# A change to a kernel

A Trainium2 kernel in raw Bass. Each change is traced through the code before it is run; then its result is given, and at the end why.

## The inputs

The reference program's inputs, by name, type and shape:

~~~text
x: float32 [64, 128, 256]
adj: float32 [64, 128, 128]
L0_gnn_Wv: float32 [256, 256]
L0_gnn_bv: float32 [256]
L0_gnn_aw: float32 [512, 1]
L0_gnn_ab: float32 [1]
L0_gnn_Wk: float32 [3, 256, 256]
L0_gnn_bk: float32 [3, 256]
L1_gnn_Wp: float32 [8, 256, 32]
L1_gnn_bp: float32 [8, 32]
L1_gnn_C: float32 [8, 32, 32]
L2_gnn_W_qk: float32 [128, 256]
L2_gnn_W_v: float32 [256, 256]
L3_gnn_W1: float32 [256, 256]
L3_gnn_b1: float32 [256]
L3_gnn_W2: float32 [256, 256]
L3_gnn_b2: float32 [256]
L3_gnn_W3: float32 [256, 256]
L3_gnn_b3: float32 [256]
~~~

## The kernel

This version passes the check below. Parts that the changes do not touch are left out, as marked.

~~~python
from contextlib import ExitStack
import concourse.bass as bass
from concourse import mybir
F32 = mybir.dt.float32
F32R = mybir.dt.float32r
ALU = mybir.AluOpType
ACT = mybir.ActivationFunctionType
AX_X = mybir.AxisListType.X
P = 128
B = 64
D = 256
C = D // P
G = 4
GROUPS = B // G
PAIRS = G // 2
H = 8
DH = D // H
QH = P // DH
E = 64
QK = 2 * E
EPS = 1e-5
TINY = 1e-12
SLOPE = 0.2
W_Y2, Y2W = 0, D + 2
W_Z = W_Y2 + C * Y2W
W_H = W_Z + C * D
W_P = W_H + C * D
W_QKV, QKVW = W_P + C * D, D + QK
W_S1 = W_QKV + C * QKVW
W_END = W_S1 + C * D
class Turn:
    def __init__(self, engine, group):
        self.engine, self.group, self.known = engine, group, {}
    def wait(self, semaphore, each, k=None):
        k = each if k is None else k
        if isinstance(self.group, int):
            value = self.group * each + k
            if value > 0:
                self.engine.wait_ge(semaphore, value)
            return
        if (each, k) not in self.known:
            self.known[each, k] = self.engine.snap(self.group * each + k)
        self.engine.wait_ge(semaphore, self.known[each, k])
def build(nc, x, xT, aT, wraw, wvT, awc, bvc, ab, bk, bpc, cT, b1c, b2c, w23, b3, out):
    with ExitStack() as ctx:
        def sb(name, shape, dt=F32):
            return ctx.enter_context(nc.sbuf_tensor(name, shape, dt))
        def sem(name):
            return ctx.enter_context(nc.semaphore(name))
# ... lines 50 to 57 left out
        z_const = sb("z_const", [P, 1])
        bk_row = sb("bk_row", [1, 3, D])
        row_raw = sb("row_raw", [1, D])
        row = sb("row", [2, D], F32R)
# ... lines 62 to 68 left out
        ident = sb("ident", [P, P])
        ones = sb("ones", [P, P])
        ones_r = sb("ones_r", [2, P], F32R)
# ... lines 72 to 76 left out
        xa_hi = sb("xa_hi", [P, C, G, P], F32R)
        xa_lo = sb("xa_lo", [P, C, G, P], F32R)
        adj_a = sb("adj_a", [P, G, P])
        y2 = sb("y2", [P, G, Y2W])
        zsum = sb("zsum", [P, G, P])
        zrelu = sb("zrelu", [P, G, P])
        zexp = sb("zexp", [P, G, P])
        alpha = sb("alpha", [P, G, P])
        rsum = sb("rsum", [P, G])
        rrec = sb("rrec", [P, G])
        trans = sb("trans", [P, G, P])
        zed = sb("zed", [P, G, D])
        ya = sb("ya", [P, G, D])
        x1 = sb("x1", [P, G, D])
# ... lines 91 to 94 left out
        xc_t = sb("xc_t", [P, C, G, P])
        attn = sb("attn", [P, PAIRS, QH, C, 2, P])
        x2 = sb("x2", [P, G, D])
        x2_kept = sb("x2_kept", [P, G, D])
        x3 = sb("x3", [P, G, D])
        adj_b = sb("adj_b", [P, G, P])
        x2_hi = sb("x2_hi", [P, C, G, P], F32R)
# ... lines 102 to 104 left out
        wsum = sb("wsum", [P, G])
        wmax = sb("wmax", [G, 1])
        wbias = sb("wbias", [G, 1])
        wexp = sb("wexp", [G, P])
        wden = sb("wden", [G, 1])
        wrec = sb("wrec", [G, 1])
        wnorm = sb("wnorm", [G, P])
        wcol = sb("wcol", [P, G])
        yb = sb("yb", [P, G, D])
        x3b = sb("x3b", [P, G, D])
        x3_hi = sb("x3_hi", [P, C, G, P], F32R)
# ... lines 116 to 125 left out
        ve = [sb(f"ve{n}", [P, G]) for n in range(4)]
        rs = [sb(f"rs{n}", [P, G]) for n in range(4)]
        ps = ctx.enter_context(nc.psum_tensor("ps", [P, 8, 512], F32))
        def bank(n):
            return ps[:, n, :]
        def half(n, j):
            return ps[:, n, j * D:(j + 1) * D]
        def quarter(n, b):
            return ps[:, n, b * P:(b + 1) * P]
        w_loaded = sem("w_loaded")
        c_zeroed = sem("c_zeroed")
        c_loaded = sem("c_loaded")
        consts = sem("consts")
        ident_ready = sem("ident_ready")
        seed_ready = sem("seed_ready")
        wva_mm = sem("wva_mm")
        wva_sb = sem("wva_sb")
        zb_sb = sem("zb_sb")
        z_const_ready = sem("z_const_ready")
# ... lines 145 to 159 left out
        si_mm = sem("si_mm")
        zsum_ready = sem("zsum_ready")
        zrelu_ready = sem("zrelu_ready")
        zexp_ready = sem("zexp_ready")
        alpha_ready = sem("alpha_ready")
        rsum_mm = sem("rsum_mm")
        rsum_ready = sem("rsum_ready")
        rrec_ready = sem("rrec_ready")
        rt_mm = sem("rt_mm")
        trans_ready = sem("trans_ready")
        xw0_mm = sem("xw0_mm")
        zed_mm = sem("zed_mm")
        zed_ready = sem("zed_ready")
        h_mm = sem("h_mm")
        x1t_mm = sem("x1t_mm")
        x1_hi_ready = sem("x1_hi_ready")
        x1_lo_ready = sem("x1_lo_ready")
# ... lines 177 to 183 left out
        score_ready = sem("score_ready")
        attn_ready = sem("attn_ready")
        xh_mm = sem("xh_mm")
        x2t_mm = sem("x2t_mm")
        x2_hi_ready = sem("x2_hi_ready")
        x2_lo_ready = sem("x2_lo_ready")
        x2_kept_ready = sem("x2_kept_ready")
# ... lines 191 to 193 left out
        qak_ready = sem("qak_ready")
# ... lines 195 to 202 left out
        wcol_ready = sem("wcol_ready")
        x3b_ready = sem("x3b_ready")
        x3t_mm = sem("x3t_mm")
# ... lines 206 to 218 left out
        y_ready = [sem(f"ln{n}_in_ready") for n in range(4)]
# ... lines 220 to 222 left out
        rs_ready = [sem(f"ln{n}_rs_ready") for n in range(4)]
        x_ready = [sem(f"ln{n}_out_ready") for n in range(4)]
        plain_loads = [(w_raw[:, 0:W_Y2 + C * Y2W].rearrange("p (c w) -> p c w", c=C)[:, :, 0:D],
                        wraw[:, 0:C * D].rearrange("p (c w) -> p c w", c=C)),
# ... lines 227 to 230 left out
        W_LOADS = 16 * len(plain_loads)
        CONSTS = 5
# ... lines 233 to 236 left out
        def _(sp):
            for dst, src in plain_loads:
                sp.dma_start(dst, src).then_inc(w_loaded, 16)
            sp.wait_ge(c_zeroed, 1)
            for h in range(H):
                r = DH * (h % QH)
                sp.dma_start(c_t[r:r + DH, h // QH, r:r + DH], cT[h]).then_inc(c_loaded, 16)
            sp.wait_ge(row_lo_ready, 1)
            sp.dma_start(row[1:2].bitcast(F32), row_lo[:].bitcast(F32)).then_inc(row_moved, 16)
            def load_xt(g):
                t = Turn(sp, g)
                t.wait(xa_lo_ready, 1, 0)
                sp.dma_start(xa_t[:], xT[g]).then_inc(xt_loaded, 16)
            def load_x(g):
                t = Turn(sp, g)
                t.wait(y_ready[0], 2, 0)
                sp.dma_start(xa[:], x_dram[g]).then_inc(x_loaded, 16)
            def load_adj_a(g):
                t = Turn(sp, g)
                t.wait(score_ready, 4, 0)
                sp.dma_start(adj_a[:], aT[g]).then_inc(adj_a_loaded, 16)
            def load_adj_b(g):
                t = Turn(sp, g)
                t.wait(o_mm, 2, 0)
                sp.dma_start(adj_b[:], aT[g]).then_inc(adj_b_loaded, 16)
            def store(g):
                t = Turn(sp, g)
                t.wait(x_ready[3], 1)
                sp.dma_start(out_dram[g], x4[:]).then_inc(stored, 16)
            def body(g, more=True, b=True, c=True):
                if more:
                    load_xt(g + 1)
                    load_x(g + 1)
                if c:
                    store(g - 2)
                if b:
                    load_adj_b(g - 1)
                if more:
                    load_adj_a(g + 1)
            load_xt(0)
            load_x(0)
            load_adj_a(0)
            body(0, b=False, c=False)
            body(1, c=False)
            body(2)
            with sp.Fori(3, GROUPS - 1) as g:
# ... lines 283 to 288 left out
        def _(pe):
            def product(dst, left, right, start, stop):
                pe.matmul(dst, left[1], right[0], start=start, stop=False, skip_group_check=True)
                pe.matmul(dst, left[0], right[1], start=False, stop=False, skip_group_check=True)
                return pe.matmul(dst, left[0], right[0], start=False, stop=stop, skip_group_check=True)
            def weights(at, width, c):
                a = at + c * width
                return w_hi[:, a:a + width], w_lo[:, a:a + width]
            def split(hi, lo, c, b):
                return hi[:, c, b, :], lo[:, c, b, :]
            def rows_times(dst, hi, lo, b, at, width, start, stop):
                for c in range(C):
                    mm = product(dst, split(hi, lo, c, b), weights(at, width, c),
                                 start and c == 0, stop and c == C - 1)
                return mm
            def turn_rows(src, first, done):
                for c in range(C):
                    for b in range(G):
                        mm = pe.transpose(quarter(first + c, b), src[:, b, c * P:(c + 1) * P], ident[:])
                    mm.then_inc(done, 1)
            def a_y2(t, p):
                t.wait(xa_hi_ready, 1)
                t.wait(xa_lo_ready, 1)
                t.wait(y_ready[1], 2, 0)
                for b in (2 * p, 2 * p + 1):
                    mm = rows_times(ps[:, b, 0:Y2W], xa_hi, xa_lo, b, W_Y2, Y2W, True, True)
                mm.then_inc(y2_mm, 1)
            def a_xw1(t, b):
                t.wait(y2_ready, 2)
                rows_times(half(2 + b // 2, b % 2), xa_hi, xa_lo, b, W_Z, D, b % 2 == 0, False)
            def a_si(t):
                t.wait(y2_ready, 2)
                for b in range(G):
                    mm = pe.transpose(quarter(0, b), y2[:, b, D + 1:D + 2].broadcast_to([P, P]), ident[:])
                mm.then_inc(si_mm, 1)
            def a_rsum(t):
                t.wait(alpha_ready, 1)
                for b in range(G):
                    mm = pe.matmul(ps[:, 1, b:b + 1], alpha[:, b, :], ones[:, 0:1], start=True, stop=True)
                mm.then_inc(rsum_mm, 1)
            def a_rt(t):
                t.wait(rrec_ready, 1)
                for b in range(G):
                    mm = pe.transpose(quarter(1, b), rrec[:, b:b + 1].broadcast_to([P, P]), ident[:])
                mm.then_inc(rt_mm, 1)
            def a_xw0(t, p):
                if p == 0:
                    t.wait(zsum_ready, 1)
                else:
                    t.wait(trans_ready, 1)
                for j in range(2):
                    pe.matmul(half(p, j), ones_r[:], row[:], start=(j == 0), stop=False, skip_group_check=True)
                    mm = rows_times(half(p, j), xa_hi, xa_lo, 2 * p + j, W_H, D, False, False)
                if p:
                    mm.then_inc(xw0_mm, 1)
            def a_ty2(t):
                t.wait(trans_ready, 1)
                for b in range(G):
                    mm = pe.matmul(half(2 + b // 2, b % 2), trans[:, b, :], y2[:, b, 0:D],
                                   start=False, stop=True, skip_group_check=True)
                    if b % 2:
                        mm.then_inc(zed_mm, 1)
            def a_tz(t):
                for p in range(PAIRS):
                    t.wait(zed_ready, 2, p + 1)
                    for j in range(2):
                        b = 2 * p + j
                        mm = pe.matmul(half(p, j), trans[:, b, :], zed[:, b, :],
                                       start=False, stop=True, skip_group_check=True)
                    mm.then_inc(h_mm, 1)
            def a_x1t(t):
                t.wait(x_ready[0], 1)
                turn_rows(x1, 2, x1t_mm)
            def a_xpt(t):
                t.wait(x1_hi_ready, 2)
                t.wait(x1_lo_ready, 2)
                for m in range(C):
                    for c in range(C):
                        w = W_P + c * D + m * P
                        mm = product(bank(m), (w_hi[:, w:w + P], w_lo[:, w:w + P]),
                                     (x1_hi[:, c], x1_lo[:, c]), c == 0, c == C - 1)
                    mm.then_inc(xpt_mm, 1)
            def a_xp(t):
                t.wait(xpt_ready, 2)
                for b in range(G):
                    for c in range(C):
                        mm = pe.transpose(ps[:, 2 + b // 2, (b % 2) * D + c * P:][:, 0:P],
                                          xp_t[:, c, b, :], ident[:])
                    if b % 2:
                        mm.then_inc(xp_mm, 1)
            def a_xct(t):
                t.wait(xpt_ready, 2)
                for c in range(C):
                    pe.matmul(bank(c), c_t[:, c, :], xp_t[:, c], start=True, stop=True).then_inc(xct_mm, 1)
            def a_scores(t, p, k):
                if p == 0:
                    t.wait(xct_ready, 2)
                    t.wait(xp_ready, 2)
                else:
                    t.wait(score_ready, 4, k + 1)
                for c in range(C):
                    for j in range(2):
                        for q in (2 * k, 2 * k + 1):
                            rows_q = slice(DH * q, DH * q + DH)
                            mm = pe.matmul(ps[:, q, (2 * c + j) * P:(2 * c + j + 1) * P],
                                           xp_t[rows_q, c, 2 * p + j, :], xc_t[rows_q, c, 2 * p + j, :],
                                           start=True, stop=True)
                mm.then_inc(score_mm, 1)
            def a_xh(t, b):
                p, j = b // 2, b % 2
                t.wait(attn_ready, 4, 2 * p + 2)
                if b == 0:
                    t.wait(score_ready, 4)
                for h in range(H):
                    mm = pe.matmul(ps[:, p, j * D + h * DH:j * D + (h + 1) * DH],
                                   attn[:, p, h % QH, h // QH, j, :],
                                   xp[:, b, h * DH:(h + 1) * DH], start=True, stop=True)
                if j:
                    mm.then_inc(xh_mm, 1)
            def b_x2t(t, bank_free):
                t.wait(x_ready[1], 1)
                if bank_free:
                    bank_free.wait(h2_ready, 2)
                turn_rows(x2, 4, x2t_mm)
            def b_qkv(t, b, bank_free):
                t.wait(x2_hi_ready, 2)
                t.wait(x2_lo_ready, 2)
                if b >= 2 and bank_free:
                    bank_free.wait(y_ready[3], 2)
                rows_times(ps[:, 4 + b, 0:QKVW], x2_hi, x2_lo, b, W_QKV, QKVW, True, True).then_inc(qkv_mm, 1)
            def c_ak(t):
                t.wait(qk_ready, 1)
                t.wait(adj_b_loaded, 16)
                for b in range(G):
                    mm = pe.matmul(ps[:, 4 + b, QKVW:QKVW + E], adj_b[:, b, :], qk[:, b, E:QK],
                                   start=True, stop=True)
                mm.then_inc(ak_mm, 1)
            def c_wt(t):
                t.wait(wsum_ready, 1)
                pe.matmul(ps[0:G, 4, D:D + P], wsum[:], ident[:], start=True, stop=True).then_inc(wt_mm, 1)
            def c_wcol(t):
                t.wait(wnorm_ready, 1)
                pe.matmul(ps[:, 5, D:D + G], wnorm[:], ident[0:G, 0:G], start=True, stop=True)\
                  .then_inc(wcol_mm, 1)
            def c_x3t(t):
                t.wait(x_ready[2], 1)
                turn_rows(x3, 4, x3t_mm)
            def c_s1(t):
                for c in range(C):
                    t.wait(x3_hi_ready, 2, c + 1)
                    t.wait(x3_lo_ready, 2, c + 1)
                    for b in range(G):
                        mm = product(half(6 + b // 2, b % 2), split(x3_hi, x3_lo, c, b), weights(W_S1, D, c),
                                     c == 0 and b % 2 == 0, c == C - 1)
                        if c == C - 1 and b % 2:
                            mm.then_inc(s1_mm, 1)
            def gcn_turn(t, s, s_ready, done):
                for p in range(PAIRS):
                    t.wait(s_ready, 2, p + 1)
                    for c in range(C):
                        for b in (2 * p, 2 * p + 1):
                            mm = pe.matmul(quarter(4 + c, b), s[:, b, c * P:(c + 1) * P], adj_b[:, b, :],
                                           start=True, stop=True)
                        if p == PAIRS - 1:
                            mm.then_inc(done, 1)
            def c_s2(t):
                for c in range(C):
                    t.wait(h1_ready, 2, c + 1)
                    for b in range(G):
                        mm = pe.matmul(half(6 + b // 2, b % 2), h1_t[:, c, b, :], w_23[:, 0, c, :],
                                       start=(c == 0 and b % 2 == 0), stop=(c == C - 1), skip_group_check=True)
                        if c == C - 1 and b % 2:
                            mm.then_inc(s2_mm, 1)
            def c_s3(t, b):
                t.wait(h2_ready, 2)
                for c in range(C):
                    mm = pe.matmul(half(6 + b // 2, b % 2), h2_t[:, c, b, :], w_23[:, 1, c, :],
                                   start=(c == 0), stop=(c == C - 1))
                if b % 2:
                    mm.then_inc(s3_mm, 1)
            def c_out(t, p):
                t.wait(s3_ready, 2, p + 1)
                for b in (2 * p, 2 * p + 1):
                    mm = pe.matmul(half(6 + p, b % 2), adj_b[:, b, :], s3[:, b, :], start=True, stop=True)
                mm.then_inc(o_mm, 1)
            pe.wait_ge(w_loaded, W_LOADS)
            for m in range(C):
                for c in range(C):
                    mm = pe.matmul(ps[:, 0, 2 * m:2 * m + 2], wv_t[:, c, m * P:(m + 1) * P], aw_c[:, :, c],
                                   start=(c == 0), stop=(c == C - 1))
            for c in range(C):
                mm = pe.matmul(ps[:, 1, 0:2], bv_c[:, c:c + 1].broadcast_to([P, P]), aw_c[:, :, c],
                               start=(c == 0), stop=(c == C - 1))
            mm.then_inc(wva_mm, 1)
            pe.wait_ge(w_hi_ready, 2)
            pe.wait_ge(w_lo_ready, 2)
            pe.wait_ge(consts, CONSTS)
            pe.wait_ge(ident_ready, 1)
            pe.wait_ge(row_moved, 16)
            pe.wait_ge(c_loaded, 16 * H)
            def body(g, a=True, b=True, c=True):
                a, b, c = (Turn(pe, g - n) if on else None for n, on in enumerate((a, b, c)))
                if a:
                    a_y2(a, 0)
                if c:
                    c_ak(c)
                if a:
                    a_y2(a, 1)
                if c:
                    c_wt(c)
                if a:
                    a_si(a)
                    a_xw1(a, 0)
                    a_xw1(a, 1)
                if c:
                    c_wcol(c)
                if a:
                    a_xw0(a, 0)
                    a_xw1(a, 2)
                    a_rsum(a)
                    a_xw1(a, 3)
                    a_rt(a)
                    a_xw0(a, 1)
                    a_ty2(a)
                if c:
                    c_x3t(c)
                if a:
                    a_tz(a)
                if c:
                    c_s1(c)
                    gcn_turn(c, s1, s1_ready, h1_mm)
                if a:
                    a_x1t(a)
                if c:
                    c_s2(c)
                if a:
                    a_xpt(a)
                if c:
                    gcn_turn(c, s2, s2_ready, h2_mm)
                if a:
                    a_xct(a)
                    a_xp(a)
                if b:
                    b_x2t(b, c)
                for n in range(4):
                    if a:
                        a_scores(a, n // 2, n % 2)
                    if c:
                        c_s3(c, n)
                if a:
                    a_xh(a, 0)
# ... lines 540 to 563 left out
        def _(act):
# ... lines 565 to 570 left out
            act.wait_ge(row_sum, 2)
            act.activation(row[0:1], row_raw[:], copy).then_inc(row_hi_ready, 1)
            def hi_part(dst, src_bank, mm, ready, t):
                for c in range(C):
                    t.wait(mm, 2, c + 1)
                    act.activation(dst[:, c], bank(src_bank + c), copy).then_inc(ready, 1)
            def out_of_psum(dst, src_bank, mm, ready, t):
                for p in range(PAIRS):
                    t.wait(mm, 2, p + 1)
                    act.activation(dst[:, 2 * p:2 * p + 2, :], bank(src_bank + p), copy).then_inc(ready, 1)
            def relu_of(dst, bias, mm, ready, t):
                for c in range(C):
                    t.wait(mm, 2, c + 1)
                    act.activation(dst[:, c], bank(4 + c), ACT.Relu, bias=bias[:, c:c + 1]).then_inc(ready, 1)
            def tanh(t, p, k):
                q = slice(2 * k, 2 * k + 2)
                t.wait(score_ready, 4, 2 * p + k + 1)
                act.activation(attn[:, p, q], attn[:, p, q], ACT.Tanh).then_inc(attn_ready, 1)
            def psum_pair(dst, src_bank, mm, ready, t, p):
                t.wait(mm, 2, p + 1)
                act.activation(dst[:, 2 * p:2 * p + 2, :], bank(src_bank + p), copy).then_inc(ready, 1)
            def body(g, a=True, b=True, c=True):
                a, b, c = (Turn(act, g - n) if on else None for n, on in enumerate((a, b, c)))
                if a:
                    for p in range(PAIRS):
                        a.wait(y2_mm, 2, p + 1)
                        act.activation(y2[:, 2 * p:2 * p + 2, :], ps[:, 2 * p:2 * p + 2, 0:Y2W], copy)\
                           .then_inc(y2_ready, 1)
                if c:
                    c.wait(wbias_ready, 1)
                    act.activation(wexp[:], ps[0:G, 4, D:D + P], exp, bias=wbias[:], scale=E ** -0.5,
                                   accum_out=wden[:]).then_inc(wexp_ready, 1)
                if a:
                    a.wait(zrelu_ready, 1)
                    act.activation(zexp[:], zrelu[:], exp).then_inc(zexp_ready, 1)
                    out_of_psum(zed, 2, zed_mm, zed_ready, a)
                if c:
                    hi_part(x3_hi, 4, x3t_mm, x3_hi_ready, c)
                    out_of_psum(s1, 6, s1_mm, s1_ready, c)
                    relu_of(h1_t, b1_c, h1_mm, h1_ready, c)
                if a:
                    hi_part(x1_hi, 2, x1t_mm, x1_hi_ready, a)
                if c:
                    out_of_psum(s2, 6, s2_mm, s2_ready, c)
                if a:
                    for m in range(C):
                        a.wait(xpt_mm, 2, m + 1)
                        act.activation(xp_t[:, m], bank(m), ident_f, bias=bp_c[:, m:m + 1])\
                           .then_inc(xpt_ready, 1)
                if c:
                    relu_of(h2_t, b2_c, h2_mm, h2_ready, c)
                if a:
                    for m in range(C):
                        a.wait(xct_mm, 2, m + 1)
                        act.activation(xc_t[:, m], bank(m), copy).then_inc(xct_ready, 1)
                if b:
                    hi_part(x2_hi, 4, x2t_mm, x2_hi_ready, b)
                    b.wait(y_ready[2], 2, 0)
                    act.activation(x2_kept[:], x2[:], copy).then_inc(x2_kept_ready, 1)
                if a:
                    tanh(a, 0, 0)
                    tanh(a, 0, 1)
                if c:
                    psum_pair(s3, 6, s3_mm, s3_ready, c, 0)
                if a:
                    tanh(a, 1, 0)
                if c:
                    psum_pair(s3, 6, s3_mm, s3_ready, c, 1)
                if a:
                    tanh(a, 1, 1)
                if b:
                    b.wait(qkv_mm, 4)
                    act.activation(qk[:], ps[:, 4:8, D:QKVW], copy).then_inc(qk_ready, 1)
            body(0, b=False, c=False)
            body(1, c=False)
# ... lines 646 to 651 left out
        def _(dve):
            dve.wait_ge(wva_mm, 1)
            for m in range(C):
                a = W_Y2 + m * Y2W + D
                cp = dve.tensor_copy(w_raw[:, a:a + 2], ps[:, 0, 2 * m:2 * m + 2])
            cp.then_inc(wva_sb, 1)
            dve.tensor_copy(z_bias[:], ps[:, 1, 0:2]).then_inc(zb_sb, 1)
            dve.tensor_tensor(row_raw[:], bk_row[:, 0, :], bk_row[:, 1, :], ALU.add).then_inc(row_sum, 1)
            dve.wait_ge(zb_sb, 1)
            dve.scalar_tensor_tensor(z_const[:], z_bias[:, 0:1], ab_c[:, 0:1], z_bias[:, 1:2],
                                     ALU.add, ALU.add).then_inc(z_const_ready, 1)
            dve.wait_ge(row_sum, 1)
            dve.tensor_tensor(row_raw[:], row_raw[:], bk_row[:, 2, :], ALU.add).then_inc(row_sum, 1)
            dve.wait_ge(w_hi_ready, 2)
            dve.tensor_tensor(w_lo[:], w_raw[:], w_hi[:].bitcast(F32), ALU.subtract).then_inc(w_lo_ready, 2)
            dve.wait_ge(row_hi_ready, 1)
            dve.tensor_tensor(row_lo[:], row_raw[:], row[0:1].bitcast(F32), ALU.subtract)\
               .then_inc(row_lo_ready, 1)
            dve.wait_ge(z_const_ready, 1)
            def lo_part(dst, hi, src_bank, hi_ready, ready, t):
                for c in range(C):
                    t.wait(hi_ready, 2, c + 1)
                    dve.tensor_tensor(dst[:, c], bank(src_bank + c), hi[:, c].bitcast(F32), ALU.subtract)\
                       .then_inc(ready, 1)
            def norm_stats(n, y, t):
                t.wait(y_ready[n], 2)
                for b in range(G):
                    op = dve.bn_stats(st[n][:, b, :], y[:, b, :])
                op.then_inc(st_ready[n], 1)
                t.wait(st_ready[n], 1)
                dve.memset(anchor[:, n:n + 1], 0.0)
                for b in range(G):
                    op = dve.bn_aggr(mv[n][:, b, :], st[n][:, b, :])
                op.then_inc(mv_ready[n], 1)
                t.wait(mv_ready[n], 1)
                dve.tensor_scalar(ve[n][:], mv[n][:, :, 1], EPS, None, ALU.add).then_inc(ve_ready[n], 1)
            def norm_rows(n, y, dst, t):
                t.wait(rs_ready[n], 1)
                for b in range(G):
                    op = dve.tensor_scalar(dst[:, b, :], y[:, b, :], mv[n][:, b, 0:1], rs[n][:, b:b + 1],
                                           ALU.subtract, ALU.mult)
                op.then_inc(x_ready[n], 1)
            def sum_relu(n, dst, mm, x_in, t, p):
                t.wait(mm, 2, p + 1)
                pair = slice(2 * p, 2 * p + 2)
                dve.scalar_tensor_tensor(dst[:, pair, :], bank(p), 0.0, x_in[:, pair, :],
                                         ALU.max, ALU.add).then_inc(y_ready[n], 1)
            def scores(t, p, k):
                t.wait(score_mm, 4, 2 * p + k + 1)
                pair = adj_a[:, 2 * p:2 * p + 2, :].rearrange("p b n -> p (b n)")
                dve.tensor_tensor(
                    attn[:, p, 2 * k:2 * k + 2].rearrange("p q c b n -> p (q c) (b n)"),
                    ps[:, 2 * k:2 * k + 2, :].rearrange("p q (c m) -> p (q c) m", c=C),
                    pair.unsqueeze(1).broadcast_to([P, 2 * C, 2 * P]), ALU.mult).then_inc(score_ready, 1)
            def body(g, a=True, b=True, c=True):
                a, b, c = (Turn(dve, g - n) if on else None for n, on in enumerate((a, b, c)))
                if c:
                    c.wait(ak_mm, 1)
                    dve.tensor_tensor(qak[:], qk[:, :, 0:E], ps[:, 4:8, QKVW:QKVW + E], ALU.mult)\
                       .then_inc(qak_ready, 1)
                    c.wait(qak_ready, 1)
                    dve.reduce_sum(wsum[:], qak[:], AX_X).then_inc(wsum_ready, 1)
                    c.wait(wt_mm, 1)
                    dve.reduce_max(wmax[:], ps[0:G, 4, D:D + P], AX_X).then_inc(wmax_ready, 1)
                    c.wait(wmax_ready, 1)
                    dve.tensor_scalar(wbias[:], wmax[:], -E ** -0.5, None, ALU.mult).then_inc(wbias_ready, 1)
                if a:
                    a.wait(si_mm, 1)
                    dve.scalar_tensor_tensor(zsum[:], bank(0).rearrange("p (b n) -> p b n", b=G), z_const[:, 0:1],
                                             y2[:, :, D:D + 1].broadcast_to([P, G, P]),
                                             ALU.add, ALU.add).then_inc(zsum_ready, 1)
                if c:
                    c.wait(wexp_ready, 1)
                    dve.reciprocal(wrec[:], wden[:]).then_inc(wrec_ready, 1)
                    c.wait(wrec_ready, 1)
                    dve.tensor_scalar(wnorm[:], wexp[:], wrec[:, 0:1], None, ALU.mult).then_inc(wnorm_ready, 1)
                if a:
                    a.wait(zsum_ready, 1)
                    dve.scalar_tensor_tensor(zrelu[:], zsum[:], SLOPE, zsum[:], ALU.mult, ALU.max)\
                       .then_inc(zrelu_ready, 1)
                if c:
                    c.wait(wcol_mm, 1)
                    dve.tensor_copy(wcol[:], ps[:, 5, D:D + G]).then_inc(wcol_ready, 1)
                    c.wait(x2_kept_ready, 1)
                    c.wait(wcol_ready, 1)
                    for i in range(G):
                        op = dve.scalar_tensor_tensor(yb[:, i, :], ps[:, 4 + i, 0:D], wcol[:, i:i + 1],
                                                      x2_kept[:, i, :], ALU.mult, ALU.add)
                        if i % 2:
                            op.then_inc(y_ready[2], 1)
                    norm_stats(2, yb, c)
                if a:
                    a.wait(rsum_mm, 1)
                    dve.tensor_scalar(rsum[:], ps[:, 1, 0:G], TINY, None, ALU.add).then_inc(rsum_ready, 1)
                    a.wait(rsum_ready, 1)
                    dve.reciprocal(rrec[:], rsum[:]).then_inc(rrec_ready, 1)
                    a.wait(rt_mm, 1)
                    dve.tensor_tensor(trans[:], alpha[:], bank(1).rearrange("p (b n) -> p b n", b=G), ALU.mult)\
                       .then_inc(trans_ready, 1)
                if c:
                    norm_rows(2, yb, x3, c)
                    lo_part(x3_lo, x3_hi, 4, x3_hi_ready, x3_lo_ready, c)
                if a:
                    a.wait(x_loaded, 16)
                    sum_relu(0, ya, h_mm, xa, a, 0)
                    sum_relu(0, ya, h_mm, xa, a, 1)
                    norm_stats(0, ya, a)
                    norm_rows(0, ya, x1, a)
                    lo_part(x1_lo, x1_hi, 2, x1_hi_ready, x1_lo_ready, a)
                    for p in range(PAIRS):
                        a.wait(xp_mm, 2, p + 1)
                        dve.tensor_copy(xp[:, 2 * p:2 * p + 2, :], bank(2 + p)).then_inc(xp_ready, 1)
                if b:
                    lo_part(x2_lo, x2_hi, 4, x2_hi_ready, x2_lo_ready, b)
# ... lines 766 to 768 left out
                if c:
                    c.wait(x3b_ready, 1)
                    for p in range(PAIRS):
                        c.wait(o_mm, 2, p + 1)
                        pair = slice(2 * p, 2 * p + 2)
                        dve.tensor_tensor(yo[:, pair, :], bank(6 + p), x3b[:, pair, :], ALU.add)\
                           .then_inc(y_ready[3], 1)
                    norm_stats(3, yo, c)
                if a:
                    sum_relu(1, ya, xh_mm, x1, a, 0)
                    sum_relu(1, ya, xh_mm, x1, a, 1)
                    norm_stats(1, ya, a)
                if c:
                    c.wait(stored, 16, 0)
                    norm_rows(3, yo, x4, c)
                if a:
                    if b:
                        b.wait(x2_kept_ready, 1)
                    norm_rows(1, ya, x2, a)
            body(0, b=False, c=False)
            body(1, c=False)
# ... lines 790 to 795 left out
        def _(pool):
            pool.memset(c_t[:], 0.0).then_inc(c_zeroed, 1)
            pool.memset(act_seed[:], 0.0).then_inc(seed_ready, 1)
            pool.memset(ident[:], 0.0).then_inc(consts, 1)
            pool.memset(ones[:], 1.0).then_inc(consts, 1)
            pool.memset(neg_half[:], -0.5).then_inc(consts, 1)
            pool.wait_ge(consts, 3)
            pool.affine_select(out=ident[:], in_=ident[:], compare_op=ALU.not_equal, fill=1.0, base=0,
                               pattern=[[-1, P]], channel_multiplier=1).then_inc(ident_ready, 1)
            pool.tensor_copy(ones_r[:], ones[0:2, :]).then_inc(consts, 2)
            def split_x(g):
                t = Turn(pool, g)
                t.wait(xw0_mm, 1, 0)
                t.wait(xt_loaded, 16)
                one = ones[:, 0:1].unsqueeze(1).unsqueeze(1).broadcast_to([P, C, G, P])
                pool.tensor_tensor(xa_hi[:], xa_t[:], one, ALU.mult).then_inc(xa_hi_ready, 1)
                t.wait(xa_hi_ready, 1)
                pool.tensor_tensor(xa_lo[:], xa_t[:], xa_hi[:].bitcast(F32), ALU.subtract)\
                    .then_inc(xa_lo_ready, 1)
            def a_alpha(t):
                t.wait(adj_a_loaded, 16)
                t.wait(zexp_ready, 1)
                pool.tensor_tensor(alpha[:], adj_a[:], zexp[:], ALU.mult).then_inc(alpha_ready, 1)
            def c_bias(t):
                t.wait(x_ready[2], 1)
                b3_all = b3_rows[:].unsqueeze(1).broadcast_to([P, G, D])
                pool.tensor_tensor(x3b[:], x3[:], b3_all, ALU.add).then_inc(x3b_ready, 1)
            def norm_scale(n, t):
                t.wait(ve_ready[n], 1)
                pool.tensor_tensor(rs[n][:], ve[n][:], neg_half[:], ALU.pow).then_inc(rs_ready[n], 1)
            def body(g, a=True, c=True, more=True):
                a, c = Turn(pool, g) if a else None, Turn(pool, g - 2) if c else None
                if a:
                    a_alpha(a)
                if c:
                    norm_scale(2, c)
                if a:
                    norm_scale(0, a)
                if c:
                    c_bias(c)
                if more:
                    split_x(g + 1)
                if c:
                    norm_scale(3, c)
                if a:
                    norm_scale(1, a)
# ... lines 842 to 851 left out
_OUT = (B, P, D)
def kernel(x, adj, L0_gnn_Wv, L0_gnn_bv, L0_gnn_aw, L0_gnn_ab, L0_gnn_Wk, L0_gnn_bk, L1_gnn_Wp, L1_gnn_bp,
# ... lines 854 to 857 left out
    def lay(a, shape, order):
        return np.ascontiguousarray(np.asarray(a).reshape(shape).transpose(order))
    def chunks(w):
        w = np.asarray(w)
        return lay(w, (C, P, w.shape[1]), (1, 0, 2))
# ... lines 863 to 884 left out
    args = [nc.dram_tensor(f"in_{n}", a.shape, mybir.dt.from_np(a.dtype), kind="ExternalInput").ap()
            for n, a in arrays.items()]
    args.append(nc.dram_tensor("out", _OUT, F32, kind="ExternalOutput").ap())
# ... lines 888 to 891 left out
~~~

## The check

Each version is built for the chip and then run in the instruction-level simulator with its race detector on. The run must end, and the outputs must be finite and agree with the reference within bounds. A version can fail by a data race, a semaphore race, a deadlock, NaN or inf, wrong values, a read of memory that it has not written, or a refusal by the build. The simulator fills memory that was never written with NaN and refuses most reads of bytes that still belong to an earlier tile.

## Change 1, to the kernel above

~~~diff
--- before.py
+++ after.py
@@ -132,6 +132,8 @@
             return ps[:, n, j * D:(j + 1) * D]
         def quarter(n, b):
             return ps[:, n, b * P:(b + 1) * P]
+        RT = ps[:, 4:8, QKVW:QKVW + P]
+        RSUM = ps[:, 7, QKVW:QKVW + G]
         w_loaded = sem("w_loaded")
         c_zeroed = sem("c_zeroed")
         c_loaded = sem("c_loaded")
@@ -261,16 +263,16 @@
                 sp.dma_start(adj_b[:], aT[g]).then_inc(adj_b_loaded, 16)
             def store(g):
                 t = Turn(sp, g)
-                t.wait(x_ready[3], 1)
+                t.wait(x_ready[3], 2)
                 sp.dma_start(out_dram[g], x4[:]).then_inc(stored, 16)
             def body(g, more=True, b=True, c=True):
                 if more:
                     load_xt(g + 1)
                     load_x(g + 1)
-                if c:
-                    store(g - 2)
                 if b:
                     load_adj_b(g - 1)
+                if c:
+                    store(g - 2)
                 if more:
                     load_adj_a(g + 1)
             load_xt(0)
@@ -301,11 +303,14 @@
                     mm = product(dst, split(hi, lo, c, b), weights(at, width, c),
                                  start and c == 0, stop and c == C - 1)
                 return mm
-            def turn_rows(src, first, done):
-                for c in range(C):
-                    for b in range(G):
-                        mm = pe.transpose(quarter(first + c, b), src[:, b, c * P:(c + 1) * P], ident[:])
-                    mm.then_inc(done, 1)
+            def turn_rows(t, src, n, first, done):
+                for p in range(PAIRS):
+                    t.wait(x_ready[n], 2, p + 1)
+                    for c in range(C):
+                        for b in (2 * p, 2 * p + 1):
+                            mm = pe.transpose(quarter(first + c, b), src[:, b, c * P:(c + 1) * P], ident[:])
+                        if p == PAIRS - 1:
+                            mm.then_inc(done, 1)
             def a_y2(t, p):
                 t.wait(xa_hi_ready, 1)
                 t.wait(xa_lo_ready, 1)
@@ -321,25 +326,24 @@
                 for b in range(G):
                     mm = pe.transpose(quarter(0, b), y2[:, b, D + 1:D + 2].broadcast_to([P, P]), ident[:])
                 mm.then_inc(si_mm, 1)
-            def a_rsum(t):
+            def a_rsum(t, free):
+                if free:
+                    free.wait(qak_ready, 1)
                 t.wait(alpha_ready, 1)
                 for b in range(G):
-                    mm = pe.matmul(ps[:, 1, b:b + 1], alpha[:, b, :], ones[:, 0:1], start=True, stop=True)
+                    mm = pe.matmul(RSUM[:, b:b + 1], alpha[:, b, :], ones[:, 0:1], start=True, stop=True)
                 mm.then_inc(rsum_mm, 1)
             def a_rt(t):
                 t.wait(rrec_ready, 1)
                 for b in range(G):
-                    mm = pe.transpose(quarter(1, b), rrec[:, b:b + 1].broadcast_to([P, P]), ident[:])
+                    mm = pe.transpose(RT[:, b, :], rrec[:, b:b + 1].broadcast_to([P, P]), ident[:])
                 mm.then_inc(rt_mm, 1)
-            def a_xw0(t, p):
-                if p == 0:
-                    t.wait(zsum_ready, 1)
-                else:
-                    t.wait(trans_ready, 1)
-                for j in range(2):
-                    pe.matmul(half(p, j), ones_r[:], row[:], start=(j == 0), stop=False, skip_group_check=True)
-                    mm = rows_times(half(p, j), xa_hi, xa_lo, 2 * p + j, W_H, D, False, False)
-                if p:
+            def a_xw0(t, b):
+                t.wait(zsum_ready, 1)
+                dst = half(b // 2, b % 2)
+                pe.matmul(dst, ones_r[:], row[:], start=(b % 2 == 0), stop=False, skip_group_check=True)
+                mm = rows_times(dst, xa_hi, xa_lo, b, W_H, D, False, False)
+                if b == G - 1:
                     mm.then_inc(xw0_mm, 1)
             def a_ty2(t):
                 t.wait(trans_ready, 1)
@@ -357,8 +361,7 @@
                                        start=False, stop=True, skip_group_check=True)
                     mm.then_inc(h_mm, 1)
             def a_x1t(t):
-                t.wait(x_ready[0], 1)
-                turn_rows(x1, 2, x1t_mm)
+                turn_rows(t, x1, 0, 2, x1t_mm)
             def a_xpt(t):
                 t.wait(x1_hi_ready, 2)
                 t.wait(x1_lo_ready, 2)
@@ -398,7 +401,7 @@
                 p, j = b // 2, b % 2
                 t.wait(attn_ready, 4, 2 * p + 2)
                 if b == 0:
-                    t.wait(score_ready, 4)
+                    t.wait(score_ready, 4, 3)
                 for h in range(H):
                     mm = pe.matmul(ps[:, p, j * D + h * DH:j * D + (h + 1) * DH],
                                    attn[:, p, h % QH, h // QH, j, :],
@@ -406,10 +409,9 @@
                 if j:
                     mm.then_inc(xh_mm, 1)
             def b_x2t(t, bank_free):
-                t.wait(x_ready[1], 1)
                 if bank_free:
                     bank_free.wait(h2_ready, 2)
-                turn_rows(x2, 4, x2t_mm)
+                turn_rows(t, x2, 1, 4, x2t_mm)
             def b_qkv(t, b, bank_free):
                 t.wait(x2_hi_ready, 2)
                 t.wait(x2_lo_ready, 2)
@@ -431,8 +433,7 @@
                 pe.matmul(ps[:, 5, D:D + G], wnorm[:], ident[0:G, 0:G], start=True, stop=True)\
                   .then_inc(wcol_mm, 1)
             def c_x3t(t):
-                t.wait(x_ready[2], 1)
-                turn_rows(x3, 4, x3t_mm)
+                turn_rows(t, x3, 2, 4, x3t_mm)
             def c_s1(t):
                 for c in range(C):
                     t.wait(x3_hi_ready, 2, c + 1)
@@ -490,25 +491,27 @@
                 a, b, c = (Turn(pe, g - n) if on else None for n, on in enumerate((a, b, c)))
                 if a:
                     a_y2(a, 0)
+                    a_y2(a, 1)
                 if c:
                     c_ak(c)
-                if a:
-                    a_y2(a, 1)
-                if c:
-                    c_wt(c)
                 if a:
                     a_si(a)
                     a_xw1(a, 0)
+                if c:
+                    c_wt(c)
+                if a:
                     a_xw1(a, 1)
+                    a_xw1(a, 2)
+                    a_xw1(a, 3)
+                    a_xw0(a, 0)
+                    a_xw0(a, 1)
                 if c:
                     c_wcol(c)
                 if a:
-                    a_xw0(a, 0)
-                    a_xw1(a, 2)
-                    a_rsum(a)
-                    a_xw1(a, 3)
+                    a_rsum(a, c)
+                    a_xw0(a, 2)
                     a_rt(a)
-                    a_xw0(a, 1)
+                    a_xw0(a, 3)
                     a_ty2(a)
                 if c:
                     c_x3t(c)
@@ -526,8 +529,8 @@
                 if c:
                     gcn_turn(c, s2, s2_ready, h2_mm)
                 if a:
+                    a_xp(a)
                     a_xct(a)
-                    a_xp(a)
                 if b:
                     b_x2t(b, c)
                 for n in range(4):
@@ -690,7 +693,8 @@
                 for b in range(G):
                     op = dve.tensor_scalar(dst[:, b, :], y[:, b, :], mv[n][:, b, 0:1], rs[n][:, b:b + 1],
                                            ALU.subtract, ALU.mult)
-                op.then_inc(x_ready[n], 1)
+                    if b % 2:
+                        op.then_inc(x_ready[n], 1)
             def sum_relu(n, dst, mm, x_in, t, p):
                 t.wait(mm, 2, p + 1)
                 pair = slice(2 * p, 2 * p + 2)
@@ -703,6 +707,11 @@
                     attn[:, p, 2 * k:2 * k + 2].rearrange("p q c b n -> p (q c) (b n)"),
                     ps[:, 2 * k:2 * k + 2, :].rearrange("p q (c m) -> p (q c) m", c=C),
                     pair.unsqueeze(1).broadcast_to([P, 2 * C, 2 * P]), ALU.mult).then_inc(score_ready, 1)
+            def weigh(t, p):
+                for b in (2 * p, 2 * p + 1):
+                    op = dve.scalar_tensor_tensor(yb[:, b, :], ps[:, 4 + b, 0:D], wcol[:, b:b + 1],
+                                                  x2_kept[:, b, :], ALU.mult, ALU.add)
+                op.then_inc(y_ready[2], 1)
             def body(g, a=True, b=True, c=True):
                 a, b, c = (Turn(dve, g - n) if on else None for n, on in enumerate((a, b, c)))
                 if c:
@@ -711,43 +720,40 @@
                        .then_inc(qak_ready, 1)
                     c.wait(qak_ready, 1)
                     dve.reduce_sum(wsum[:], qak[:], AX_X).then_inc(wsum_ready, 1)
+                if a:
+                    a.wait(si_mm, 1)
+                    dve.scalar_tensor_tensor(zsum[:], bank(0).rearrange("p (b n) -> p b n", b=G), z_const[:, 0:1],
+                                             y2[:, :, D:D + 1].broadcast_to([P, G, P]),
+                                             ALU.add, ALU.add).then_inc(zsum_ready, 1)
+                    a.wait(zsum_ready, 1)
+                    dve.scalar_tensor_tensor(zrelu[:], zsum[:], SLOPE, zsum[:], ALU.mult, ALU.max)\
+                       .then_inc(zrelu_ready, 1)
+                if c:
                     c.wait(wt_mm, 1)
                     dve.reduce_max(wmax[:], ps[0:G, 4, D:D + P], AX_X).then_inc(wmax_ready, 1)
                     c.wait(wmax_ready, 1)
                     dve.tensor_scalar(wbias[:], wmax[:], -E ** -0.5, None, ALU.mult).then_inc(wbias_ready, 1)
-                if a:
-                    a.wait(si_mm, 1)
-                    dve.scalar_tensor_tensor(zsum[:], bank(0).rearrange("p (b n) -> p b n", b=G), z_const[:, 0:1],
-                                             y2[:, :, D:D + 1].broadcast_to([P, G, P]),
-                                             ALU.add, ALU.add).then_inc(zsum_ready, 1)
-                if c:
                     c.wait(wexp_ready, 1)
                     dve.reciprocal(wrec[:], wden[:]).then_inc(wrec_ready, 1)
                     c.wait(wrec_ready, 1)
                     dve.tensor_scalar(wnorm[:], wexp[:], wrec[:, 0:1], None, ALU.mult).then_inc(wnorm_ready, 1)
-                if a:
-                    a.wait(zsum_ready, 1)
-                    dve.scalar_tensor_tensor(zrelu[:], zsum[:], SLOPE, zsum[:], ALU.mult, ALU.max)\
-                       .then_inc(zrelu_ready, 1)
-                if c:
                     c.wait(wcol_mm, 1)
                     dve.tensor_copy(wcol[:], ps[:, 5, D:D + G]).then_inc(wcol_ready, 1)
+                if a:
+                    a.wait(rsum_mm, 1)
+                    dve.tensor_scalar(rsum[:], RSUM, TINY, None, ALU.add).then_inc(rsum_ready, 1)
+                    a.wait(rsum_ready, 1)
+                    dve.reciprocal(rrec[:], rsum[:]).then_inc(rrec_ready, 1)
+                if c:
                     c.wait(x2_kept_ready, 1)
                     c.wait(wcol_ready, 1)
-                    for i in range(G):
-                        op = dve.scalar_tensor_tensor(yb[:, i, :], ps[:, 4 + i, 0:D], wcol[:, i:i + 1],
-                                                      x2_kept[:, i, :], ALU.mult, ALU.add)
-                        if i % 2:
-                            op.then_inc(y_ready[2], 1)
+                    weigh(c, 0)
+                if a:
+                    a.wait(rt_mm, 1)
+                    dve.tensor_tensor(trans[:], alpha[:], RT, ALU.mult).then_inc(trans_ready, 1)
+                if c:
+                    weigh(c, 1)
                     norm_stats(2, yb, c)
-                if a:
-                    a.wait(rsum_mm, 1)
-                    dve.tensor_scalar(rsum[:], ps[:, 1, 0:G], TINY, None, ALU.add).then_inc(rsum_ready, 1)
-                    a.wait(rsum_ready, 1)
-                    dve.reciprocal(rrec[:], rsum[:]).then_inc(rrec_ready, 1)
-                    a.wait(rt_mm, 1)
-                    dve.tensor_tensor(trans[:], alpha[:], bank(1).rearrange("p (b n) -> p b n", b=G), ALU.mult)\
-                       .then_inc(trans_ready, 1)
                 if c:
                     norm_rows(2, yb, x3, c)
                     lo_part(x3_lo, x3_hi, 4, x3_hi_ready, x3_lo_ready, c)
@@ -817,7 +823,7 @@
                 t.wait(zexp_ready, 1)
                 pool.tensor_tensor(alpha[:], adj_a[:], zexp[:], ALU.mult).then_inc(alpha_ready, 1)
             def c_bias(t):
-                t.wait(x_ready[2], 1)
+                t.wait(x_ready[2], 2)
                 b3_all = b3_rows[:].unsqueeze(1).broadcast_to([P, G, D])
                 pool.tensor_tensor(x3b[:], x3[:], b3_all, ALU.add).then_inc(x3b_ready, 1)
             def norm_scale(n, t):
~~~

### Trace

1. The diff, hunk by hunk.
- New views: `RT = ps[:, 4:8, QKVW:QKVW + P]` and `RSUM = ps[:, 7, QKVW:QKVW + G]`. QKVW = 256 + 128 = 384, so RT is columns 384–511 of banks 4–7 and RSUM is columns 384–387 of bank 7.
- SP: `store` waits `x_ready[3]` with each = 2, and `load_adj_b` now precedes `store`.
- PE: `turn_rows` runs by pairs with its own `x_ready[n]` waits; `a_rsum` targets RSUM with a `free` wait; `a_rt` targets RT; `a_xw0` runs per batch and waits only `zsum_ready`; `a_x1t`, `b_x2t`, `c_x3t` are adapted; the first `a_xh` waits `score_ready` 3; the body is reordered, with `a_xp` ahead of `a_xct`.
- DVE: `norm_rows` increments `x_ready` twice; `weigh` is new; the a and c blocks are interleaved anew.
- Pool: `c_bias` waits `x_ready[2]` 2.

2. `x_ready` counts. `if b % 2: op.then_inc(x_ready[n], 1)` gives 2 per group. Printed waiters: `store` (2g+2), `c_bias` (2g+2), `turn_rows` (2g+1, 2g+2). For group 0 the values are 1 and 2, for group 5 they are 11 and 12. All printed waiters are converted. Lines 766–768 of the DVE body are not shown; no printed line puts a further waiter there.

3. `turn_rows`. At p = 0 it writes quarters 0 and 1 of banks first and first+1; at p = 1 quarters 2 and 3, with `done` incremented after b = 3 for each c. The Trainium skill states that matmuls complete in program order, so the increment for c = 0 covers its earlier p = 0 transposes. Consumers `hi_part` and `lo_part` still read bank c only after `done` reaches c+1.
Are the banks free at the first half? For `a_x1t`, banks 2 and 3 were read into `zed`, and `a_tz` waited both `zed_ready` counts. For `b_x2t`, `h2_ready` is still awaited. For `c_x3t`, x3 rows follow `st_ready[2]` and `y_ready[2]`, so both `weigh` calls have finished, and `a_ty2` waited `trans_ready` earlier on PE. These close.

4. `a_xw0`. b = 0, 1 write bank 0 and b = 2, 3 write bank 1, with start on even b. Bank 0 was last read by `zsum`, which is awaited. Bank 1 was last read into `y2`, and `a_si` waited `y2_ready` 2. The old `trans_ready` wait protected the rsum and rt data in bank 1; those now live elsewhere. `a_rt` between b = 2 and b = 3 touches banks 4–7, so it does not clear bank 1's bits. `xw0_mm` fires at b = 3, after every PE use of `xa_hi` and `xa_lo`. No fault here.

5. `a_xh` with `score_ready` 3. The count 3 covers (p, k) = (1, 0), which read banks 0 and 1. The last score read, (1, 1), is on banks 2 and 3, and b = 0..3 of `a_xh` write banks 0 and 1. The attn wait remains. `a_xp` before `a_xct`: banks 2 and 3 were freed by `x1_lo_ready` inside `a_xpt`, and banks 0 and 1 by `xpt_ready`. Both orders are acyclic with ACT and DVE.

6. SP order. `load_adj_b(g-1)` waits `o_mm` ≥ 2(g-1), which is reached in PE body g by `c_out` of group g-2; the following `store(g-2)` waits a later event of that body. No cycle appears.

7. Deadlock in the new interleaving. DVE: qak, wsum, zsum, zrelu, wmax, wbias, wrec, wnorm, wcol, rsum, rrec, weigh 0, trans, weigh 1. PE: y2, `c_ak`, `a_si`, xw1(0), `c_wt`, the rest of xw1, xw0(0), xw0(1), `c_wcol`, `a_rsum`, xw0(2), `a_rt`, xw0(3), `a_ty2`. ACT: y2, wexp, zexp, zed. Each DVE wait has its PE producer earlier in PE order: `wt_mm` needs `wsum_ready` only; wexp needs `wbias_ready`; `c_wcol` needs `wnorm_ready`; alpha needs zexp, which follows wexp. Everything unwinds.

8. Bytes of RSUM and RT. The ak product occupies columns 384–447 of banks 4–7, read by qak; `free.wait(qak_ready, 1)` orders `a_rsum`, and so `a_rt`, after it. `wt` uses columns 256–383 of bank 4, and `wcol` columns 256–259 of bank 5. The v columns 0–255 are not overwritten. RSUM bytes are rewritten by `a_rt` only after `rrec_ready`, which follows `rsum_ready`. In bodies 0 and 1 c is off, and the first `b_qkv` comes at the end of body 1, so no free wait is needed. A start flag clears bits, not data. Byte for byte, nothing overlaps.

9. Does anything use banks 4–7 from another engine while `a_rt` writes them? DVE issues `dve.reciprocal(rrec[:], rsum[:]).then_inc(rrec_ready, 1)`, then `c.wait(x2_kept_ready, 1)`, `c.wait(wcol_ready, 1)`, then `weigh(c, 0)`, which reads `ps[:, 4 + b, 0:D]` for b = 0, 1: banks 4 and 5, all partitions. PE issues `t.wait(rrec_ready, 1)` then `pe.transpose(RT[:, b, :], ...)` for b = 0..3: banks 4, 5, 6, 7, all partitions.
Take g = 2 (a = 2, c = 0). `rrec_ready` reaching 3 releases PE. `x2_kept_ready` was met in the previous body, and `wcol_ready` was met just before. The DVE then waits `rt_mm` only after `weigh(c, 0)`, and `a_rt` waits no `y_ready[2]`. So the TensorE writes to banks 4 and 5 and the VectorE reads of them have no order between them. The intervening xw0(2) on PE may delay `a_rt`, but it is no order.

10. Is that a fault when columns differ? On PSUM, the Trainium skill says that TensorE writing and VectorE reading one bank and quadrant at once raise `PSUM_COLLISION`, even at disjoint columns, and asks for semaphores per bank. The version before kept this: rt was in bank 1, and no PE write to banks 4–7 was possible between `wcol_mm` and `x_ready[2]`. Other pairs: `weigh(c, 1)` on banks 6 and 7 follows the `rt_mm` wait, and `a_rsum` on bank 7 runs while DVE is at most on bank 5 (the wcol copy). Only `weigh(c, 0)` is exposed, in every body with both a and c on.

11. Weighing. Counts, deadlock order, bytes and accumulation flags all close. The unordered pair in step 9 stands on every schedule as a missing order, though it would be harmless if the detector compared bytes only. The forecast is a PSUM bank conflict between `a_rt` and `weigh(c, 0)`, first met in body 2.

Verdict before the run: it fails with a data race (chance of passing: 27 in 100).

### Result

The version failed with a data race.

~~~text
PsumBankConflict: PSUM bank conflict (core 0): PE WRITE(ps) and the earlier DVE READ(ps) both use PSUM bank 4, partitions 0-31, and nothing orders them: the earlier instruction is DVE instruction #112 and engine PE is only synchronized with DVE instructions through #111.
Prior Instruction I-2186 : DVE TensorScalarPtr wait:S[wcol_ready]>=1 out=[dt.float32@yb_set:[[1024, 128], [1, 256]]] in=[dt.float32@ps_set+2048:[[4096, 128], [1, 256]], dt.float32@wcol_set:[[4, 128], [1, 1]], dt.float32@x2_kept_set:[[1024, 128], [1, 256]]] op0=AluOpType.mult reverse0=False op1=AluOpType.add reverse1=False apply_transpose=False is_tensor_scalar_addr=False is_scalar_tensor_tensor=True is_tensor_tensor_scan=False negate_second_output=False 
Current Instruction I-774 :  PE Matmult wait:S[rrec_ready]>=3 out=[dt.float32@ps_set+2432:[[4096, 128], [1, 128]]] in=[dt.float32@ident_set:[[128, 128], [1, 128]], dt.float32@rrec_set:[[4, 128], [0, 128]]] start_tensor_calc=True stop_tensor_calc=True is_transpose=True tile_size=(128, 128) tile_position=(0, 0) 
~~~

## Trying a fix

Step 9 found this pair. DVE instruction #112 is the first read of `weigh(c, 0)`, on bank 4; PE's `a_rt` holds only `rrec_ready` >= 3, which reaches #111. `a_rt` must also await group c's first `y_ready[2]` increment, which keeps the new DVE interleaving.

~~~diff
--- before.py
+++ after.py
@@ -334,5 +334,7 @@
                     mm = pe.matmul(RSUM[:, b:b + 1], alpha[:, b, :], ones[:, 0:1], start=True, stop=True)
                 mm.then_inc(rsum_mm, 1)
-            def a_rt(t):
+            def a_rt(t, free):
+                if free:
+                    free.wait(y_ready[2], 2, 1)
                 t.wait(rrec_ready, 1)
                 for b in range(G):
@@ -511,5 +513,5 @@
                     a_rsum(a, c)
                     a_xw0(a, 2)
-                    a_rt(a)
+                    a_rt(a, c)
                     a_xw0(a, 3)
                     a_ty2(a)
~~~

The first increment follows both reads of banks 4 and 5, while `weigh(c, 1)` stays behind `rt_mm`, so every weighing is ordered against `a_rt`. No cycle forms: `weigh(c, 0)` needs only `x2_kept_ready` from the previous body and `wcol_ready`, whose PE producer precedes `a_rt`. The second increment comes after the wait, so the count is safe. What remains is a hidden second fault or an unshown `x_ready` waiter. Chance of passing: 88 in 100.

The patched version passed the check.

The run confirms the added wait: the check passes, though not run on a chip. It cures the fault by ordering TensorE behind the reads of banks 4 and 5. It gives up the overlap of `a_rt` with `weigh(c, 0)`, even for the transposes into banks 6 and 7. Moving `weigh(c, 0)` behind the `rt_mm` wait would also order the pair (not run). "needs only" is inexact: `a.wait(rsum_mm, 1)` also precedes it; its producer `a_rsum` comes before `a_rt`.

## Why change 1 failed

The deciding rule stands in the message and in the Trainium skill's page on PSUM: two engines on one bank and quadrant must be ordered, whatever the columns.

In the passing kernel `a_rt` wrote `quarter(1, b)`, and after `c_wcol` PE wrote banks 4–7 again only from `c_x3t` on, after `x_ready[2]`.

On a chip, when the accesses overlap in time, that page says a collision raises an error and readers mostly get wrong data (not run).

The trace in hindsight. The forecast was right, and by the right cause: steps 9 and 10 hold.

One false phrase, step 8: "Byte for byte, nothing overlaps". RT's columns 384–511 contain the ak product's 384–447 and RSUM's 384–387; those pairs are ordered by `qak_ready` and `rrec_ready`, not disjoint.

The result settles step 11's doubt whether only bytes are compared: banks are. Step 2 rested partly on left-out lines of the DVE body; the patched version keeps its `x_ready` counts and passes.

To carry over. When a matmul or transpose result moves into spare columns of a PSUM bank, list every other engine's access around the write to that bank, at any column, in the quadrants written, and find an order for each one. Disjoint columns do not help.
